# A change to a kernel

A Trainium2 kernel in raw Bass for eight cores. Each change is traced through the code before it is run; then its result is given, and at the end why.

## The inputs

The reference program's inputs, by name, type and shape, before any split over the cores:

~~~text
x: float32 [4, 256, 128]
ctx_1024: float32 [4, 512, 128]
L0_attn_wq: float32 [128, 8, 128]
L0_attn_wk: float32 [128, 8, 128]
L0_attn_wv: float32 [128, 8, 128]
L0_attn_wo: float32 [8, 128, 128]
L0_xattn_cos: float32 [512, 32]
L0_xattn_sin: float32 [512, 32]
L0_xattn_ln_lat_g: float32 [128]
L0_xattn_ln_lat_b: float32 [128]
L0_xattn_ln_ctx_g: float32 [128]
L0_xattn_ln_ctx_b: float32 [128]
L0_xattn_Wq: float32 [128, 1024]
L0_xattn_Wkv: float32 [128, 2048]
L0_xattn_Wo: float32 [1024, 128]
L0_xattn_bo: float32 [128]
L0_ffn_ln1_w: float32 [128]
L0_ffn_ln1_b: float32 [128]
L0_ffn_ln2_w: float32 [128]
L0_ffn_ln2_b: float32 [128]
L0_ffn_Wqkv: float32 [128, 384]
L0_ffn_bqkv: float32 [384]
L0_ffn_Wo: float32 [128, 128]
L0_ffn_bo: float32 [128]
L0_ffn_gate_W: float32 [128, 8]
L0_ffn_fc1_w: float32 [8, 512, 128]
L0_ffn_fc1_b: float32 [8, 512]
L0_ffn_fc2_w: float32 [8, 128, 512]
L0_ffn_fc2_b: float32 [8, 128]
~~~

## The kernel

This version passes the check below. Parts that the changes do not touch are left out, as marked.

~~~python
from collections import namedtuple
from contextlib import ExitStack
import numpy as np
import concourse.bass as bass
from concourse import mybir
F32 = mybir.dt.float32
F32R = mybir.dt.float32r
BF16 = mybir.dt.bfloat16
U32 = mybir.dt.uint32
ALU = mybir.AluOpType
ACT = mybir.ActivationFunctionType
AX = mybir.AxisListType
CORES = 8
P = 128
D = 128
B, S = 4, 256
NT = S // P
SC = 512
# ... lines 19 to 25 stand in the diff
FT = FF // P
EPS = 1e-5
MASKED = -1e30
CLIP_LO, CLIP_HI = float(np.exp(np.float32(-11.0))), float(np.exp(np.float32(11.0)))
C_ID, C_MASK, C_IOTA, C_LOW = 0, P, 3 * P, 3 * P + E
# ... lines 31 to 37 left out
def wait(eng, sem, n):
    if n > 0:
        eng.wait_ge(sem, n)
# ... lines 41 to 43 left out
def build(nc, ctx, a, out):
    def sb(name, shape, dt=F32):
        return ctx.enter_context(nc.sbuf_tensor(name, shape, dt))
    def sem(name):
        return ctx.enter_context(nc.semaphore(name))
    def sems(text):
        return [sem(n) for n in text.split()]
    PS = ctx.enter_context(nc.psum_tensor("PS", [P, 8, 512], F32))
    def bank(i):
        return PS[:, i, :]
    def mm3(pe, o, w_hi, w_lo, m_hi, m_lo, start=True, stop=True):
        pe.matmul(o, w_hi, m_hi, start=start, stop=False)
        pe.matmul(o, w_hi, m_lo, start=False, stop=False)
        return pe.matmul(o, w_lo, m_hi, start=False, stop=stop)
    def keep_clock(pe, n, o):
        for _ in range(n):
            pe.matmul(o, idle[:, 0:P], idle[:], start=True, stop=True)
    idle = sb("idle", [P, 512], BF16)
    const = sb("const", [P, N_CONST])
    ident = const[:, C_ID:C_ID + P]
# ... lines 64 to 83 left out
    cT_hi, cT_lo = sb("cT_hi", [P, SC], F32R), sb("cT_lo", [P, SC], F32R)
    lT = sb("lT", [P, S])
# ... lines 86 to 92 left out
    experts = arena_a[:, 0:E * N_EXP].rearrange("p (e n) -> p e n", e=E)
    aw_hi, aw_lo = sb("aw_hi", [P, AH * 256], F32R), sb("aw_lo", [P, AH * 256], F32R)
# ... lines 95 to 126 stand in the diff
    fmx, fden, frd = (sb(n, [P, 2, 4]) for n in ("fmx", "fden", "frd"))
# ... lines 128 to 141 left out
    in_const, in_xT, in_rope, in_ctx, in_vec, in_xtok, in_cs = sems(
# ... lines 143 to 149 left out
        return Norm(*(sem(f"{name}_{s}") for s in ("raw", "stats", "eps", "rstd", "out")),
                    sb(f"{name}_stat", [P, n, 6]), sb(f"{name}_mv", [P, n, 2]),
                    sb(f"{name}_r", [P, n]), n)
# ... lines 153 to 184 left out
    def ln2_rstd(pool, ln, i):
        pool.wait_ge(ln.eps, i + 1)
        pool.tensor_tensor(ln.r[:, i, :], ln.v[:, i, :], half[:, 0:NT], ALU.pow).then_inc(ln.rstd, 1)
    def ln2_apply(dve, ln, i, src, dst, tiles, done):
        dve.wait_ge(ln.rstd, i + 1)
        for t in range(tiles):
            dve.tensor_scalar(dst[:, t, :], src[:, t, :], ln.mv[:, t, 0:1], ln.r[:, i, t:t + 1],
                              ALU.subtract, ALU.mult).then_inc(done, 1)
    p_warm, p_mask, p_xT, p_idle, p_half, p_zero = sems("p_warm p_mask p_xT p_idle p_half p_zero")
    a_whi, a_wlo, a_whi2, a_wlo2, a_W, a_wvhi, a_wvlo, a_V, a_vsb = sems(
        "a_whi a_wlo a_whi2 a_wlo2 a_W a_wvhi a_wvlo a_V a_vsb")
    a_qk, a_rot, a_sum, a_S, a_max, a_exp, a_rden, a_prob, a_PT, a_pT, a_PV = sems(
# ... lines 197 to 204 stand in the diff
        "f_wq f_qb f_lb f_T f_act f_QK f_V f_hid f_std f_zero f_vsb m2_x2b")
    g_S, g_max, g_exp, g_rd, g_prob, g_PT, g_pTa, g_pTv, g_O, g_oT, g_Y = sems(
        "g_S g_max g_exp g_rd g_prob g_PT g_pTa g_pTv g_O g_oT g_Y")
# ... lines 208 to 237 stand in the diff
    AW_PARTS = [(0, 256), (256, 512), (512, 1024), (1024, 1536), (1536, 2048)]
# ... lines 239 to 242 left out
    with nc.Block() as block:
        @block.sync
        def _(sp):
            sp.dma_start(xT[:], a["xT"]).then_inc(in_xT, 16)
            def aw_part(c):
                sp.dma_start(aw[:, c * 512:(c + 1) * 512], a["a_w"][c]).then_inc(in_aw[c], 16)
            def xw_part(c):
                cs = slice(c * 512, c * 512 + 512)
                sp.dma_start(xw[:, cs], a["x_w"][:, cs]).then_inc(in_xw[c], 16)
            def wvo_part(g):
                sp.dma_start(awvo[:, g], a["a_wvo"][g]).then_inc(in_wvo[g], 16)
            aw_part(0)
            sp.dma_start(a_rope, a["a_rope"]).then_inc(in_rope, 16)
            aw_part(1)
            sp.dma_start(ctx_tok[:], a["ctx_tok"]).then_inc(in_ctx, 16)
            wvo_part(0)
# ... lines 259 to 268 stand in the diff
            sp.dma_start(x_tok[:], a["x_tok"]).then_inc(in_xtok, 16)
            sp.dma_start(rows[:], a["rows"]).then_inc(in_late, 16)
            sp.dma_start(x_wo[:], a["x_wo"]).then_inc(in_late, 16)
# ... lines 272 to 276 left out
            sp.wait_ge(a_PV, AH)
# ... lines 278 to 281 left out
            sp.wait_ge(out_done, 16)
# ... lines 283 to 301 stand in the diff
                for j in range(4):
# ... lines 303 to 306 left out
            keep_clock(pe, IDLE_START, bank(YB))
            for k in range(AH + 4):
                for u in ((0, 1) if k == 0 else (k + 1,)):
                    if u < AH:
# ... lines 311 to 313 left out
                        for j in range(2):
                            ws = slice(u * 256 + j * P, u * 256 + j * P + P)
# ... lines 316 to 347 left out
                if 0 <= u < AH:
# ... lines 349 to 355 left out
                    pe.matmul(s[:, S:3 * P], q[:, P:S], kk[:, P:S], start=False, stop=True,
                              skip_group_check=True).then_inc(a_S, 1)
                if k == 1:
                    pe.wait_ge(ln_c.out, CT)
                    for t in range(CT):
                        last = pe.transpose(PS[:, CB, t * P:(t + 1) * P], ctx_tok[:, t, :], ident)
                    last.then_inc(c_T, 1)
# ... lines 363 to 463 stand in the diff
                pe.wait_ge(ln_2.out, t + 1)
                last = pe.transpose(PS[:, TB, t * P:(t + 1) * P], norm[:, t, :], ident)
            last.then_inc(f_T, 1)
            keep_clock(pe, IDLE_T, bank(QK_BANK[0]))
# ... lines 468 to 473 left out
            def group_scores(g, p):
                pe.wait_ge(f_std, g + 1)
                wait(pe, g_exp, 4 * (g - 1) + 2 * p + 2)
                for hh in (2 * p, 2 * p + 1):
                    pe.matmul(PS[:, SB + hh, 0:S], ident16[:], mask16[:, 0:2, :], start=True, stop=False,
                              skip_group_check=True)
# ... lines 480 to 531 left out
            HB, EB, GB, TB, BB = 0, (2, 3, 7), 4, 5, 6
# ... lines 533 to 564 left out
        def _(act):
# ... lines 566 to 569 left out
            def split_aw(c):
                cs = slice(*AW_PARTS[c])
                act.wait_ge(in_aw[max(c - 1, 0)], 16)
                act.copy(aw_hi[:, cs], aw[:, cs]).then_inc(a_whi2, 1)
            act.wait_ge(in_const, 16)
            act.copy(ident16[:], ident).then_inc(p_mask, 1)
            for j in (0, 2):
                last = act.copy(mask16[:, j:j + 2, :].rearrange("p a b -> p (a b)"),
# ... lines 578 to 590 stand in the diff
                act.copy(wvo_hi[:], bank(WV)).then_inc(a_wvhi, 1)
            split_aw(2)
            act.wait_ge(c_neg, 1)
            for t in range(CT):
                act.activation(ctx_tok[:, t, :], ctx_tok[:, t, :], ACT.Identity, bias=c_mean[:, t:t + 1])\
                   .then_inc(c_sub, 1)
            for k in range(AH + 3):
# ... lines 598 to 618 left out
                if k == 0:
                    act.wait_ge(ln_c.rstd, 1)
                    act.wait_ge(p_zero, 1)
                    for t in range(CT):
                        act.wait_ge(c_sub, t + 1)
                        act.activation(ctx_tok[:, t, :], ctx_tok[:, t, :], ACT.Identity, bias=zero[:],
                                       scale=ln_c.r[:, t:t + 1]).then_inc(ln_c.out, 1)
                if k == 1:
                    act.wait_ge(c_T, 1)
                    act.wait_ge(in_vec, 16)
                    act.activation(cT[:], bank(CB), ACT.Identity, bias=vec[:, V_CTX + 1:V_CTX + 2],
                                   scale=vec[:, V_CTX:V_CTX + 1]).then_inc(c_act, 1)
                    act.wait_ge(c_act, 1)
                    act.copy(cT_hi[:], cT[:]).then_inc(c_hi, 1)
# ... lines 633 to 637 left out
                if c is not None:
# ... lines 639 to 680 stand in the diff
                           scale=vec[:, V_LN1:V_LN1 + 1]).then_inc(f_act, 1)
            def high(g):
                act.wait_ge(f_lb, 2)
                act.wait_ge(f_QK, g + 1)
                for j, cols in enumerate((slice(0, P), slice(P, 3 * P))):
                    act.activation(f_hi[:, g, cols], PS[:, QK_BANK[g], cols], ACT.Identity,
                                   bias=low_bias[:, j, g:g + 1], scale=const[:, C_LOW + j:C_LOW + j + 1])\
# ... lines 688 to 715 left out
            HB, TB = 0, 5
            act.wait_ge(d_T, 1)
            act.activation(nT[:], PS[:, TB, 0:P], ACT.Identity, bias=vec[:, V_LN2 + 1:V_LN2 + 2],
                           scale=vec[:, V_LN2:V_LN2 + 1]).then_inc(d_nT, 1)
# ... lines 720 to 729 left out
        def _(dve):
# ... lines 731 to 733 left out
            dve.tensor_tensor(xT_lo[:], xT[:], xT_hi[:].bitcast(F32), ALU.subtract).then_inc(p_xT, 1)
            def low_aw(c):
                cs = slice(*AW_PARTS[c])
                dve.tensor_tensor(aw_lo[:, cs], aw[:, cs], aw_hi[:, cs].bitcast(F32), ALU.subtract)\
                   .then_inc(a_wlo, 1)
            for c in range(2):
                cs = slice(*AW_PARTS[c])
                dve.wait_ge(in_aw[0], 16)
                dve.tensor_copy(aw_hi[:, cs], aw[:, cs]).then_inc(a_whi, 1)
# ... lines 743 to 763 stand in the diff
                    dve.wait_ge(a_S, u + 1)
                    s = bank(SB + u % 2)
                    dve.tensor_reduce(nmax[:, u % 2, 0:1], s[:, 0:S], AX.X, ALU.max, negate=True)
                    dve.tensor_reduce(nmax[:, u % 2, 1:2], s[:, S:3 * P], AX.X, ALU.max, negate=True)\
                       .then_inc(a_max, 1)
                u = k
                if u < AH:
                    dve.wait_ge(a_qk, u + 1)
                    dve.wait_ge(in_rope, 16)
                    wait(dve, a_S, u - 1)
                    raw = bank(QK + u % 2)
# ... lines 775 to 777 left out
                    for r in range(2):
                        to, fr = slice(64 * r, 64 * r + 64), slice(64 - 64 * r, 128 - 64 * r)
# ... lines 780 to 782 left out
                    last.then_inc(a_rot, 1)
                if k == 0:
# ... lines 785 to 788 left out
                    dve.tensor_scalar(c_mean[:], ln_c.mv[:, :, 0], -1.0, None, ALU.mult).then_inc(c_neg, 1)
                if k == 2:
# ... lines 791 to 797 stand in the diff
                    dve.reciprocal(rden[:, u % 2, :], den[:, u % 2, :]).then_inc(a_rden, 1)
                    dve.wait_ge(a_rden, u + 1)
                    wait(dve, a_PT, u - 1)
                    for i in range(2):
                        cols = slice(S * i, S + P * i)
                        dve.tensor_scalar(prob[:, u % 2, cols], PS[:, SB + u % 2, cols], rden[:, u % 2, i:i + 1],
                                          None, ALU.mult).then_inc(a_prob, 1)
                if k in (1, 4):
# ... lines 806 to 812 stand in the diff
            for t in range(NT):
                dve.tensor_tensor(total[:, t, :], total[:, t, :], x_tok[:, t, :], ALU.add).then_inc(ln_1.sum, 1)
# ... lines 815 to 841 stand in the diff
                   .then_inc(ln_2.sum, 1)
            ln2_stats(dve, ln_2, resid)
            ln2_apply(dve, ln_2, 0, resid, norm, NT, ln_2.out)
            ln2_apply(dve, ln_2, 1, resid, x2, 1, ln_2.first)
            SB, PT, VB, YB = 3, 0, 2, 7
# ... lines 847 to 854 left out
            def group_max(g, p):
                hs = slice(2 * p, 2 * p + 2)
# ... lines 857 to 859 left out
            def group_norm(g, p):
                hs = slice(2 * p, 2 * p + 2)
# ... lines 862 to 868 left out
            def values():
                dve.wait_ge(f_V, 1)
                dve.wait_ge(f_zero, 1)
                dve.tensor_tensor(fv[:, :, :, 0:FD],
                                  PS[:, VB, 0:S].rearrange("p (t h d) -> p t h d", t=NT, d=FD),
                                  rows[:, 2, :].rearrange("p (h d) -> p h d", d=FD).unsqueeze(1)
                                  .to_broadcast([P, NT, FH, FD]), ALU.add).then_inc(f_vsb, 1)
# ... lines 876 to 903 left out
            GB, BB, EB = 4, 6, (2, 3, 7)
# ... lines 905 to 929 left out
            for e in range(E):
                dve.wait_ge(e_Y, e + 1)
                dve.wait_ge(e_acc, e + 1)
                dve.scalar_tensor_tensor(acc[:, 0, :], PS[:, EB[e % 3], 0:D], gates[:, e:e + 1], acc[:, 0, :],
                                         ALU.mult, ALU.add).then_inc(e_acc, 1)
# ... lines 935 to 938 left out
        def _(pool):
            def low_aw(c):
                cs = slice(*AW_PARTS[c])
# ... lines 942 to 974 stand in the diff
            pool.memset(euler[:], float(np.e))
            pool.memset(ones[:], 1.0).then_inc(x_ones, 1)
            pool.wait_ge(p_half, 1)
            for k in range(AH + 3):
                if k == 1:
                    ln_rstd(pool, ln_c)
                if k < AH:
# ... lines 982 to 991 stand in the diff
                    c = POOL_XW[k]
                    cs = slice(XW_CHUNKS[c], XW_CHUNKS[c] + 512)
                    pool.wait_ge(x_whi, c + 1)
# ... lines 995 to 1020 stand in the diff
            pool.tensor_scalar(qk_bias[:, 0, :], vec[:, V_BQ:V_BQ + FG], FD ** -0.5, None, ALU.mult).then_inc(f_qb, 1)
            pool.tensor_copy(qk_bias[:, 1, :], vec[:, V_BK:V_BK + FG]).then_inc(f_qb, 1)
            pool.wait_ge(f_qb, 2)
            for j in range(2):
                pool.tensor_scalar(low_bias[:, j, :], qk_bias[:, j, :], const[:, C_LOW + j:C_LOW + j + 1], None,
                                   ALU.mult).then_inc(f_lb, 1)
# ... lines 1027 to 1033 stand in the diff
            pool.wait_ge(ln_2.first, 1)
            pool.tensor_tensor(resid[:, 0, :], x2[:, 0, :], rows[:, 1, :], ALU.add).then_inc(m2_x2b, 1)
# ... lines 1036 to 1038 left out
            pool.tensor_tensor(res3[:], x2[:, 0, :], x3[:, 0, :], ALU.add).then_inc(d_res, 1)
            ln_rstd(pool, ln_o)
def constants(h):
# ... lines 1042 to 1046 left out
    part = np.arange(P) % 32 // FD
# ... lines 1048 to 1057 left out
def kernel(**x):
    import concourse.bacc as bacc
    from concourse.bass_utils import run_bass_kernel_spmd
    x = {k: np.asarray(v) for k, v in x.items()}
    def tiles(v):
# ... lines 1063 to 1068 stand in the diff
    bqk = np.broadcast_to(bqk, (2 * FG, 4, 4, FD)).reshape(2 * FG, P).T
    f_wo = np.zeros((4, 32, FG, D), np.float32)
    f_wo[:, :FD] = x["L0_ffn_Wo"].reshape(FG, 4, FD, D).transpose(1, 2, 0, 3)
    fc1 = x["L0_ffn_fc1_w"].transpose(0, 2, 1)
# ... lines 1073 to 1080 stand in the diff
                                         x["L0_ffn_ln2_w"], x["L0_ffn_ln2_b"]], 1), bqk], 1),
        "rows": np.broadcast_to(np.stack([x["L0_xattn_bo"], x["L0_ffn_bo"],
                                          x["L0_ffn_bqkv"][2 * D:]])[None], (P, 3, D)),
# ... lines 1084 to 1091 stand in the diff
        "gate_w": x["L0_ffn_gate_W"],
        "fc2_b": x["L0_ffn_fc2_b"],
        "experts": np.concatenate([fc1, fc2, fb1], 2),
    }
    shared = {k: np.ascontiguousarray(v) for k, v in shared.items()}
    maps = []
    for core in range(CORES):
        b, h = divmod(core, 2)
        const, rope = constants(h)
        xs = x["x"][b].reshape(NT, P, D)[[h, 1 - h]]
# ... lines 1102 to 1117 left out
~~~

## The check

Each version is built for the chip and then run in the instruction-level simulator with its race detector on. The run must end, and the outputs must be finite and agree with the reference within bounds. A version can fail by a data race, a semaphore race, a deadlock, NaN or inf, wrong values, a read of memory that it has not written, or a refusal by the build. The simulator fills memory that was never written with NaN and refuses most reads of bytes that still belong to an earlier tile.

## Change 1, to the kernel above

~~~diff
--- before.py
+++ after.py
@@ -19,7 +19,8 @@
 CT = SC // P
 AH = 8
 XH, XD = 16, 64
-XP = XH // 2
+XQ = XH // 4
+XS = 2 * XQ
 FH, FD = 16, 8
 FG = FH // 4
 E, FF = 8, 512
@@ -95,32 +96,30 @@
     wvo_hi, wvo_lo = sb("wvo_hi", [P, 512], F32R), sb("wvo_lo", [P, 512], F32R)
     v_sb = sb("v_sb", [P, NT, AH * D])
     nmax, den, rden = (sb(n, [P, 2, 2]) for n in ("nmax", "den", "rden"))
-    krot = sb("krot", [P, 2, CT, 512])
-    k_t2 = sb("k_t2", [P, 2, 512])
-    k_term = sb("k_term", [P, 512])
-    x_cos = sb("x_cos", [P, CT, XD // 2])
-    x_sin = sb("x_sin", [P, CT, XD // 2])
-    x_sin2 = sb("x_sin2", [P, CT, 2, XD // 2])
+    kT = sb("kT", [P, XQ, 2, SC])
+    k_t2 = sb("k_t2", [P, 2, SC])
+    x_cos = sb("x_cos", [P, SC])
+    x_sin = sb("x_sin", [P, SC])
     arena_x = sb("arena_x", [P, 16 * 256])
     xw = arena_x[:, 0:2048]
-    xp = arena_x[:].rearrange("p (b i t n) -> p b i t n", b=2, i=2, t=CT)
+    xp = arena_x[:].rearrange("p (b i c n) -> p b i c n", b=2, i=4, c=2)
     xw_hi, xw_lo = sb("xw_hi", [P, 2048], F32R), sb("xw_lo", [P, 2048], F32R)
     xwq = sb("xwq", [P, XH * XD])
-    xv = sb("xv", [P, CT, XP, 2, XD])
-    kS = sb("kS", [P, 2, SC])
-    qS = sb("qS", [P, 2, S])
-    ones = sb("ones", [P, XD])
-    xs2 = sb("xs2", [P, 2, 2, S])
-    xs1 = sb("xs1", [P, 2, 2, S])
+    xv = sb("xv", [P, CT, XH, 2, 32])
+    qS = sb("qS", [P, 2, 2 * S])
+    ones = sb("ones", [P, 32])
+    xs = sb("xs", [P, 2, 4, S])
+    xs_b = sb("xs_b", [P, 4, S])
+    k_term = xs[:, 1].rearrange("p (a i) n -> p a (i n)", a=2)
     xrd = sb("xrd", [P, S])
     OT = v_sb[:].rearrange("p t (u n) -> p (t u) n", n=S)
-    x_wo = sb("x_wo", [P, XP, D])
+    x_wo = sb("x_wo", [P, 2 * XQ, D])
     f_wqk = sb("f_wqk", [P, 2 * FG * P])
     f_wv = sb("f_wv", [P, D])
     f_wo = sb("f_wo", [P, FG, D])
     fT = sb("fT", [P, S])
     f_hi, f_st = sb("f_hi", [P, FG, 3 * P], F32R), sb("f_st", [P, FG, 3 * P], F32R)
-    fv = xv[:].rearrange("p t u i d -> p (t u i d)")[:, 0:NT * FH * 32]\
+    fv = xv[:].rearrange("p t h a d -> p (t h a d)")[:, 0:NT * FH * 32]\
         .rearrange("p (t h d) -> p t h d", t=NT, h=FH)
     fs = arena_x[:, 0:2048].rearrange("p (b h n) -> p b h n", b=2, h=4)
     fpT = arena_x[:, 2048:4096].rearrange("p (b j n) -> p b j n", b=2, j=8)
@@ -197,8 +196,8 @@
         "a_qk a_rot a_sum a_S a_max a_exp a_rden a_prob a_PT a_pT a_PV")
     c_neg, c_sub, c_T, c_act, c_hi, c_lo = sems("c_neg c_sub c_T c_act c_hi c_lo")
     l_T, l_act, l_res, m_x1b = sems("l_T l_act l_res m_x1b")
-    x_sinp, x_whi, x_wlo, x_ones, x_kv, x_kvout, x_t1, x_t2, x_pt, x_ksum, x_T, x_kT = sems(
-        "x_sinp x_whi x_wlo x_ones x_kv x_kvout x_t1 x_t2 x_pt x_ksum x_T x_kT")
+    x_whi, x_wlo, x_ones, x_kv, x_kvout, x_kprod, x_pt, x_ksum = sems(
+        "x_whi x_wlo x_ones x_kv x_kvout x_kprod x_pt x_ksum")
     x_Q, x_qT, x_S, x_exp, x_clip, x_s2, x_s1, x_O, x_D, x_rd, x_on, x_Y = sems(
         "x_Q x_qT x_S x_exp x_clip x_s2 x_s1 x_O x_D x_rd x_on x_Y")
     f_wq, f_qb, f_lb, f_T, f_act, f_QK, f_V, f_hid, f_std, f_zero, f_vsb, m2_x2b = sems(
@@ -208,30 +207,28 @@
     d_x3, d_res, d_T, d_nT, d_G, d_gl, d_top, d_ti, d_tf, d_w, d_e, d_one, d_g, d_gT, d_gTs, d_B = sems(
         "d_x3 d_res d_T d_nT d_G d_gl d_top d_ti d_tf d_w d_e d_one d_g d_gT d_gTs d_B")
     e_H, e_gelu, e_Y, e_acc = sems("e_H e_gelu e_Y e_acc")
-    KV = [("key", 0, 0), ("key", 0, 1), ("key", 0, 2), ("key", 0, 3), ("key", 1, 0), ("key", 1, 1),
-          ("key", 1, 2), ("key", 1, 3)] + [("value", n // CT, n % CT) for n in range(2 * CT)]
-    KV_BANK = [2] * 7 + [7, 0] * 3 + [7, 7, 7]
+    KV = [("key", 0, 0), ("key", 0, 1), ("key", 1, 0), ("key", 1, 1), ("value", 0, 0), ("value", 0, 1),
+          ("value", 0, 2), ("key", 2, 0), ("value", 0, 3), ("key", 2, 1), ("value", 1, 0), ("value", 1, 1),
+          ("key", 3, 0), ("value", 1, 2), ("key", 3, 1), ("value", 1, 3)]
+    KV_BANK = [2] * 7 + [7, 0, 1, 2, 0, 7, 0, 2, 0]
     KV_MID = {8: 6, 9: 8}
     KV_END = {2: 0, 3: 1, 4: 2, 5: 3, 6: 4, 7: 5, 8: 7, 9: 9, 10: 10}
     KV_NORM, KV_LATE = range(11, 15), range(15, 16)
+    KV_DVE = [j for j, (kind, n, _) in enumerate(KV) if kind == "key" and n >= 2]
+    KV_ACT = [j for j in range(len(KV)) if j not in KV_DVE]
     XK, XV = 0, 1024
     XW_CHUNKS = [XK, XK + 512, XV, XV + 512]
-    ROPE_DVE = [(0, 3), (1, 0), (1, 1)]
-    ROPE_POOL = [(0, 0), (0, 1), (0, 2), (1, 2), (1, 3)]
-    ROTATED = [(0, 0), (0, 1), (0, 2), (0, 3), (1, 0), (1, 2), (1, 1), (1, 3)]
-    POOL_ROPE = {4: ((0, 0), (0, 1)), 5: ((0, 2),), 6: ((1, 0), (1, 1)), 7: ((1, 2), (2, 0)), 8: ((2, 1), (2, 2))}
+    POOL_ROPE = {4: ((0, 0), (0, 1)), 5: ((0, 2),), 6: ((0, 3), (0, 4)), 7: ((0, 5), (1, 0)), 8: ((1, 1),),
+                 9: ((1, 2), (1, 3)), 10: ((1, 4), (1, 5))}
     POOL_XW = {1: 0, 3: 1, 5: 2, 8: 3}
-    def q_bank(u):
-        return 0 if u == 1 else 2
-    def sum_bank(u):
-        return 2 if u == XP - 1 else 7
-    def out_bank(u):
-        return 3 if u == XP - 1 else 7
-    def rotated(g, st):
-        return ROTATED.index((g, st)) + 1
-    def kv_column(j):
-        kind, g, _ = KV[j]
-        return (XK if kind == "key" else XV) + 512 * g
+    def out_bank(n):
+        return (7, 2)[n % 2]
+    def query_place(n, part):
+        return (1 - part, 0) if n == 0 else (1, part * S)
+    def kv_columns(j):
+        kind, n, part = KV[j]
+        return slice(XK + 256 * n + P * part, XK + 256 * n + P * part + P) if kind == "key" else \
+            slice(XV + 512 * n, XV + 512 * n + 512)
     IDLE_START, IDLE_LN1, IDLE_LN2, IDLE_T, IDLE_S, IDLE_LN3 = 10, 4, 10, 3, 6, 8
     COPY_ACT = (0, 1)
     QK_BANK = (0, 1, 2, 7)
@@ -259,10 +256,10 @@
             xw_part(0)
             aw_part(2)
             xw_part(1)
+            aw_part(3)
+            wvo_part(1)
             sp.dma_start(x_cos[:], a["x_cos"]).then_inc(in_cs, 16)
             sp.dma_start(x_sin[:], a["x_sin"]).then_inc(in_cs, 16)
-            aw_part(3)
-            wvo_part(1)
             xw_part(2)
             xw_part(3)
             sp.dma_start(xwq[:], a["x_w"][:, 2048:3072]).then_inc(in_late, 16)
@@ -283,19 +280,29 @@
         @block.tensor
         def _(pe):
             QK, CB, SB, PT, YB, WV = 0, 2, 3, 5, 6, 7
+            def drained(j):
+                if j in KV_DVE:
+                    pe.wait_ge(x_kprod, KV_DVE.index(j) + 1)
+                else:
+                    pe.wait_ge(x_kvout, KV_ACT.index(j) + 1)
             def kv_tile(j):
                 pe.wait_ge(c_lo, 1)
-                pe.wait_ge(x_wlo, XW_CHUNKS.index(kv_column(j)) + 1)
+                if j in KV_LATE:
+                    pe.wait_ge(x_qT, 2)
+                ws = kv_columns(j)
+                pe.wait_ge(x_wlo, XW_CHUNKS.index(ws.start // 512 * 512) + 1)
                 earlier = [i for i in range(j) if KV_BANK[i] == KV_BANK[j]]
                 if earlier:
-                    pe.wait_ge(x_kvout, earlier[-1] + 1)
+                    drained(earlier[-1])
                 elif KV_BANK[j] == WV:
                     pe.wait_ge(a_vsb, 4)
-                elif KV_BANK[j] == QK:
-                    pe.wait_ge(a_rot, AH - 1)
-                t = slice(KV[j][2] * P, KV[j][2] * P + P)
-                ws = slice(kv_column(j), kv_column(j) + 512)
-                mm3(pe, bank(KV_BANK[j]), cT_hi[:, t], cT_lo[:, t], xw_hi[:, ws], xw_lo[:, ws]).then_inc(x_kv, 1)
+                elif KV_BANK[j] in (QK, QK + 1):
+                    pe.wait_ge(a_rot, AH - 1 + KV_BANK[j] - QK)
+                if KV[j][0] == "key":
+                    mm3(pe, bank(KV_BANK[j]), xw_hi[:, ws], xw_lo[:, ws], cT_hi[:], cT_lo[:]).then_inc(x_kv, 1)
+                else:
+                    t = slice(KV[j][2] * P, KV[j][2] * P + P)
+                    mm3(pe, bank(KV_BANK[j]), cT_hi[:, t], cT_lo[:, t], xw_hi[:, ws], xw_lo[:, ws]).then_inc(x_kv, 1)
             def value_output_weights(g):
                 pe.wait_ge(in_wvo[g], 16)
                 wait(pe, a_vsb, 2 * g)
@@ -363,101 +370,102 @@
                     value_output_weights(0)
                 if k in KV_END:
                     kv_tile(KV_END[k])
-            YB, TB, QB, SB, OB = 0, 1, 2, 3, 7
-            def keys_T(u):
-                pe.wait_ge(x_ksum, CT * (u // 4 + 1))
-                wait(pe, x_kT, u)
-                for st in range(CT):
-                    last = pe.transpose(PS[:, TB, st * P:(st + 1) * P],
-                                        krot[:, u // 4, st, (u % 4) * P:(u % 4 + 1) * P], ident)
-                last.then_inc(x_T, 1)
+            YB, QB, SB = 0, 1, 3
             for j in KV_NORM:
                 kv_tile(j)
-            keys_T(0)
-            keep_clock(pe, IDLE_LN1, bank(SB))
-            pe.wait_ge(x_kvout, 7)
+            drained(9)
             for t in range(NT):
                 pe.wait_ge(ln_1.out, t + 1)
                 last = pe.transpose(PS[:, QB, t * P:(t + 1) * P], norm[:, t, :], ident)
             last.then_inc(l_T, 1)
-            def queries(u):
+            def queries(n):
                 pe.wait_ge(l_act, 1)
                 pe.wait_ge(in_late, LATE)
-                if u == 1:
-                    pe.wait_ge(x_kvout, 1 + max(j for j in KV_NORM if KV_BANK[j] == q_bank(u)))
+                wait(pe, x_qT, 2 * n)
+                wait(pe, x_rd, n - 1)
+                for part in range(2):
+                    w = (2 * n + part) * P
+                    b, c = query_place(n, part)
+                    if (n, part) == (0, 1):
+                        drained(13)
+                    pe.matmul(PS[:, b, c:c + S], xwq[:, w:w + P], lT[:],
+                              start=True, stop=True, skip_group_check=True).then_inc(x_Q, 1)
+            def scores(s):
+                n, j = s // 2, s % 2
+                pe.wait_ge(x_ksum, 2 * n + 2)
+                if s == 0:
+                    pe.wait_ge(l_res, 1)
+                wait(pe, x_exp, 2 * s)
+                for c in range(2):
+                    ks = slice((2 * j + c) * P, (2 * j + c + 1) * P)
+                    for part in range(2):
+                        pe.wait_ge(x_qT, 2 * n + 1 + part)
+                        for i in range(4):
+                            r = slice(32 * i, 32 * i + 32)
+                            last = pe.matmul(PS[:, SB + i, c * S:(c + 1) * S], kT[r, n, part, ks],
+                                             qS[r, n % 2, part * S:(part + 1) * S], start=(part == 0),
+                                             stop=(part == 1), skip_group_check=True)
+                last.then_inc(x_S, 1)
+            def denominators(n):
+                pe.wait_ge(x_ones, 1)
+                pe.wait_ge(x_qT, 2 * min(n + 1, XQ - 1) + 2)
+                wait(pe, x_rd, n)
+                if n < XQ - 1:
+                    pe.wait_ge(x_s1, 2 * n + 2)
                 else:
-                    wait(pe, x_qT, u)
-                pe.matmul(PS[:, q_bank(u), 0:S], xwq[:, u * P:(u + 1) * P], lT[:],
-                          start=True, stop=True).then_inc(x_Q, 1)
-            def scores(u, j):
-                pe.wait_ge(x_kT, u + 1)
-                pe.wait_ge(x_qT, u + 1)
-                wait(pe, x_exp, 2 * u + j - 1)
-                if u == 0 and j == 1:
-                    pe.wait_ge(l_res, 1)
+                    pe.wait_ge(x_s2, 4 * n + 2)
+                for i in range(4):
+                    last = pe.matmul(PS[32 * i:32 * i + 32, QB, 0:S], ones[:], xs[:, n % 2, i, :],
+                                     start=True, stop=(n < XQ - 1), skip_group_check=True)
+                if n == XQ - 1:
+                    pe.wait_ge(x_clip, 2 * XS)
+                    for c in range(2):
+                        for i in range(4):
+                            last = pe.matmul(PS[32 * i:32 * i + 32, QB, 0:S], ones[:], xp[:, 1, i, c, :],
+                                             start=False, stop=(c == 1), skip_group_check=True)
+                last.then_inc(x_D, 1)
+            def values(s):
+                n, j = s // 2, s % 2
+                pe.wait_ge(x_clip, 2 * s + 2)
+                pe.wait_ge(x_kvout, len(KV_ACT))
+                pe.wait_ge(x_kprod, len(KV_DVE))
+                wait(pe, x_on, 2 * n - 2)
                 for c in range(2):
-                    st = 2 * j + c
-                    for i in range(2):
-                        r = slice(64 * i, 64 * i + 64)
-                        last = pe.matmul(PS[:, SB + 2 * j + i, c * S:(c + 1) * S], kS[r, u % 2, st * P:(st + 1) * P],
-                                         qS[r, u % 2, :], start=True, stop=True, skip_group_check=True)
-                last.then_inc(x_S, 1)
-            def denominators(u):
-                if u == XP - 1:
-                    pe.wait_ge(x_clip, 2 * u + 2)
-                else:
-                    pe.wait_ge(x_s1, u + 1)
-                pe.wait_ge(x_ones, 1)
-                parts = CT if u == XP - 1 else 1
-                for st in range(parts):
-                    for i in range(2):
-                        p = xp[:, u % 2, i, st, :] if u == XP - 1 else xs1[:, u % 2, i, :]
-                        last = pe.matmul(PS[64 * i:64 * i + 64, sum_bank(u), S:2 * S], ones[:], p,
-                                         start=(st == 0), stop=(st == parts - 1), skip_group_check=True)
-                last.then_inc(x_D, 1)
-            def pair_sums(u):
-                if sum_bank(u) != OB:
-                    denominators(u)
-                pe.wait_ge(x_clip, 2 * u + 2)
-                pe.wait_ge(x_kvout, len(KV))
-                if out_bank(u) == OB:
-                    wait(pe, x_on, u)
-                else:
-                    pe.wait_ge(x_exp, 2 * XP)
-                for st in range(CT):
-                    for i in range(2):
-                        last = pe.matmul(PS[64 * i:64 * i + 64, out_bank(u), 0:S], xv[:, st, u, i, :],
-                                         xp[:, u % 2, i, st, :], start=(st == 0), stop=(st == CT - 1),
-                                         skip_group_check=True)
+                    for part in range(2):
+                        for i in range(4):
+                            last = pe.matmul(PS[32 * i:32 * i + 32, out_bank(n), part * S:(part + 1) * S],
+                                             xv[:, 2 * j + c, 4 * n + i, part, :], xp[:, s % 2, i, c, :],
+                                             start=(j == 0 and c == 0 and part == 0), stop=(j == 1 and c == 1),
+                                             skip_group_check=True)
                 last.then_inc(x_O, 1)
-                if sum_bank(u) == OB:
-                    denominators(u)
-            queries(0)
-            queries(1)
-            scores(0, 0)
-            scores(0, 1)
-            for k in range(XP + 2):
-                if k + 1 < XP:
-                    keys_T(k + 1)
-                if k + 2 < XP:
-                    queries(k + 2)
-                if 0 < k < XP:
-                    scores(k, 0)
-                    scores(k, 1)
-                if k == 0:
-                    for j in KV_LATE:
-                        kv_tile(j)
-                u = k - 1
-                if 0 <= u < XP:
-                    pair_sums(u)
-                u = k - 2
-                if u >= 0:
-                    pe.wait_ge(x_kvout, len(KV))
+            def outputs(n):
+                pe.wait_ge(x_kvout, len(KV_ACT))
+                for part in range(2):
+                    u = 2 * n + part
                     pe.wait_ge(x_on, u + 1)
                     for t in range(NT):
                         last = pe.matmul(PS[:, YB, t * D:(t + 1) * D], OT[:, u, t * P:(t + 1) * P], x_wo[:, u, :],
-                                         start=(u == 0 and t == 0), stop=(u == XP - 1), skip_group_check=True)
-                    last.then_inc(x_Y, 1)
+                                         start=(u == 0 and t == 0), stop=(u == 2 * XQ - 1), skip_group_check=True)
+                last.then_inc(x_Y, 1)
+            queries(0)
+            for s in range(XS + 1):
+                if s < XS:
+                    scores(s)
+                if s == 0:
+                    for j in KV_LATE:
+                        kv_tile(j)
+                    queries(1)
+                if s % 2 == 1 and 1 < s // 2 + 1 < XQ:
+                    queries(s // 2 + 1)
+                if s == XS:
+                    denominators(XQ - 1)
+                if s > 0:
+                    values(s - 1)
+                if s % 2 == 0 and 0 < s < XS:
+                    denominators(s // 2 - 1)
+                if s % 2 == 1 and s >= 3:
+                    outputs((s - 3) // 2)
+            outputs(XQ - 1)
             TB, VB, SB, PT, OB, YB = 7, 2, 3, 0, 2, 7
             keep_clock(pe, IDLE_LN2, bank(TB))
             for t in range(NT):
@@ -578,13 +586,15 @@
                                 const[:, C_MASK:C_MASK + 2 * P])
             last.then_inc(p_mask, 1)
             def kv_out(j):
-                kind, g, st = KV[j]
+                kind, n, st = KV[j]
+                if j in KV_DVE:
+                    return
                 act.wait_ge(x_kv, j + 1)
                 if kind == "key":
-                    act.copy(krot[:, g, st, :], bank(KV_BANK[j])).then_inc(x_kvout, 1)
+                    act.copy(kT[:, n, st, :], bank(KV_BANK[j])).then_inc(x_kvout, 1)
                 else:
-                    act.copy(xv[:, st, 4 * g:4 * g + 4, :, :],
-                             bank(KV_BANK[j]).rearrange("p (u i d) -> p u i d", u=4, i=2)).then_inc(x_kvout, 1)
+                    act.copy(xv[:, st, 8 * n:8 * n + 8, :, :],
+                             bank(KV_BANK[j]).rearrange("p (h a d) -> p h a d", h=8, a=2)).then_inc(x_kvout, 1)
             CB, SB, PT, WV = 2, 3, 5, 7
             def high_wvo(g):
                 act.wait_ge(a_W, g + 1)
@@ -639,42 +649,36 @@
                     cs = slice(XW_CHUNKS[c], XW_CHUNKS[c] + 512)
                     act.wait_ge(in_xw[XW_CHUNKS[c] // 512], 16)
                     act.copy(xw_hi[:, cs], xw[:, cs]).then_inc(x_whi, 1)
-            TB, QB, SB = 1, 2, 3
+            QB, SB = 1, 3
             for j in KV_NORM:
                 kv_out(j)
-            def keys_copy(u):
-                act.wait_ge(x_T, u + 1)
-                wait(act, x_S, 2 * u - 2)
-                act.copy(kS[:, u % 2, :], PS[:, TB, :]).then_inc(x_kT, 1)
-            def queries_copy(u):
-                act.wait_ge(x_Q, u + 1)
-                wait(act, x_S, 2 * u - 2)
-                act.copy(qS[:, u % 2, :], PS[:, q_bank(u), 0:S]).then_inc(x_qT, 1)
-            keys_copy(0)
+            def queries_copy(n, parts):
+                act.wait_ge(x_Q, 2 * n + parts.stop)
+                wait(act, x_S, 2 * n - 2)
+                w = (parts.stop - parts.start) * S
+                b, c = query_place(n, parts.start)
+                act.copy(qS[:, n % 2, parts.start * S:parts.stop * S], PS[:, b, c:c + w])\
+                    .then_inc(x_qT, parts.stop - parts.start)
             act.wait_ge(l_T, 1)
             act.activation(lT[:], PS[:, QB, 0:S], ACT.Identity, bias=vec[:, V_LAT + 1:V_LAT + 2],
                            scale=vec[:, V_LAT:V_LAT + 1]).then_inc(l_act, 1)
-            queries_copy(0)
-            queries_copy(1)
-            for k in range(XP):
-                def exps(j):
-                    act.wait_ge(x_S, 2 * k + j + 1)
-                    wait(act, x_O, k - 1)
-                    wait(act, x_s2, 2 * (k - 2) + j + 1)
-                    act.activation(xp[:, k % 2, :, 2 * j:2 * j + 2, :].rearrange("p i t n -> p i (t n)"),
-                                   PS[:, SB + 2 * j:SB + 2 * j + 2, :], ACT.Exp, scale=XD ** -0.5).then_inc(x_exp, 1)
-                if k == 0:
-                    exps(0)
-                if k + 1 < XP:
-                    keys_copy(k + 1)
-                if k > 0:
-                    exps(0)
-                exps(1)
-                if k == 0:
+            queries_copy(0, slice(0, 1))
+            queries_copy(0, slice(1, 2))
+            for s in range(XS):
+                for m in range(2):
+                    act.wait_ge(x_S, s + 1)
+                    wait(act, x_O, s - 1)
+                    if s >= 2:
+                        act.wait_ge(x_s2, 2 * (s - 2) + m + 1)
+                    act.activation(xp[:, s % 2, 2 * m:2 * m + 2, :, :].rearrange("p i c n -> p (i c n)"),
+                                   PS[:, SB + 2 * m:SB + 2 * m + 2, :].rearrange("p a n -> p (a n)"),
+                                   ACT.Exp, scale=XD ** -0.5).then_inc(x_exp, 1)
+                if s == 0:
                     for j in KV_LATE:
                         kv_out(j)
-                if k + 2 < XP:
-                    queries_copy(k + 2)
+                    queries_copy(1, slice(0, 2))
+                if s % 2 == 1 and 1 < s // 2 + 1 < XQ:
+                    queries_copy(s // 2 + 1, slice(0, 2))
             TB, SB, PT, OB = 7, 3, 0, 2
             act.wait_ge(f_T, 1)
             act.activation(fT[:], PS[:, TB, 0:S], ACT.Identity, bias=vec[:, V_LN1 + 1:V_LN1 + 2],
@@ -743,21 +747,14 @@
                 dve.wait_ge(a_whi, c + 1)
                 low_aw(c)
             QK, SB, YB, WV = 0, 3, 6, 7
-            half_swap = "p (g a i) -> p g a i"
-            def key_rope(m):
-                g, st = ROPE_DVE[m]
-                raw = krot[:, g, st, :].rearrange(half_swap, g=8, a=2)
-                dve.wait_ge(x_kvout, KV.index(("key", g, st)) + 1)
-                dve.wait_ge(x_sinp, 2)
-                if m >= 2:
-                    dve.wait_ge(x_ksum, rotated(*ROPE_DVE[m - 2]))
-                dve.tensor_tensor(k_t2[:, m % 2, :].rearrange(half_swap, g=8, a=2), raw[:, :, ::-1, :],
-                                  x_sin2[:, st, :, :].unsqueeze(1).to_broadcast([P, 8, 2, XD // 2]),
-                                  ALU.mult).then_inc(x_t1, 1)
-                dve.wait_ge(x_t1, m + 1)
-                dve.tensor_tensor(raw, raw,
-                                  x_cos[:, st, :].unsqueeze(1).unsqueeze(1).to_broadcast([P, 8, 2, XD // 2]),
-                                  ALU.mult).then_inc(x_t2, 1)
+            def key_products(n, part):
+                j = KV.index(("key", n, part))
+                dve.wait_ge(x_kv, j + 1)
+                dve.wait_ge(in_cs, 32)
+                raw = bank(KV_BANK[j])
+                dve.tensor_tensor(kT[:, n, part, :], raw, x_cos[:], ALU.mult)
+                wait(dve, x_ksum, 2 * n - 1 + part if n > 2 else 0)
+                dve.tensor_tensor(k_t2[:, part, :], raw, x_sin[:], ALU.mult).then_inc(x_kprod, 1)
             for k in range(AH + 3):
                 u = k - 2
                 if 0 <= u < AH:
@@ -791,7 +788,7 @@
                     dve.wait_ge(c_hi, 1)
                     dve.tensor_tensor(cT_lo[:], cT[:], cT_hi[:].bitcast(F32), ALU.subtract).then_inc(c_lo, 1)
                 if k == AH + 1:
-                    key_rope(0)
+                    key_products(2, 0)
                 u = k - 2
                 if 0 <= u < AH:
                     dve.wait_ge(a_exp, 2 * u + 2)
@@ -806,7 +803,7 @@
                     dve.wait_ge(a_wvhi, k // 4 + 1)
                     dve.tensor_tensor(wvo_lo[:], bank(WV), wvo_hi[:].bitcast(F32), ALU.subtract).then_inc(a_wvlo, 1)
                 if k == AH + 2:
-                    key_rope(1)
+                    key_products(2, 1)
             dve.wait_ge(a_PV, AH)
             dve.wait_ge(in_xtok, 16)
             total = PS[:, YB, 0:NT * D].rearrange("p (t d) -> p t d", t=NT)
@@ -815,27 +812,33 @@
             ln2_stats(dve, ln_1, total)
             ln2_apply(dve, ln_1, 0, total, norm, NT, ln_1.out)
             dve.tensor_copy(resid[:], total).then_inc(l_res, 1)
-            YB, TB, QB, OB = 0, 1, 2, 7
-            key_rope(2)
-            for k in range(XP + 1):
-                def clip(j):
-                    dve.wait_ge(x_exp, 2 * k + j + 1)
-                    p = xp[:, k % 2, :, 2 * j:2 * j + 2, :].rearrange("p i t n -> p i (t n)")
-                    dve.tensor_scalar(p, p, CLIP_LO, CLIP_HI, ALU.max, ALU.min).then_inc(x_clip, 1)
-                if k < XP:
-                    clip(0)
-                    clip(1)
-                if k == XP - 1:
+            YB, QB = 0, 1
+            for part in range(2):
+                key_products(3, part)
+            def clip(s, m):
+                dve.wait_ge(x_exp, 2 * s + m + 1)
+                p = xp[:, s % 2, 2 * m:2 * m + 2, :, :].rearrange("p i c n -> p (i c n)")
+                dve.tensor_scalar(p, p, CLIP_LO, CLIP_HI, ALU.max, ALU.min).then_inc(x_clip, 1)
+            def normalise(n, pieces):
+                dve.wait_ge(x_D, n + 1)
+                dve.reciprocal(xrd[:], PS[:, QB, 0:S]).then_inc(x_rd, 1)
+                dve.wait_ge(x_rd, n + 1)
+                dve.wait_ge(x_O, 2 * n + 2)
+                w = 2 // pieces
+                for part in range(0, 2, w):
+                    dve.tensor_tensor(OT[:, 2 * n + part:2 * n + part + w, :],
+                                      PS[:, out_bank(n), part * S:(part + w) * S]
+                                      .rearrange("p (w n) -> p w n", w=w),
+                                      xrd[:].unsqueeze(1).to_broadcast([P, w, S]), ALU.mult).then_inc(x_on, w)
+            for s in range(XS):
+                if s % 2 == 1 and s >= 3:
+                    normalise((s - 3) // 2, 1)
+                for m in range(2):
+                    clip(s, m)
+                if s == XS - 2:
                     ln2_apply(dve, ln_1, 1, resid, x1, NT, ln_1.first)
-                u = k - 1
-                if 0 <= u < XP:
-                    dve.wait_ge(x_D, u + 1)
-                    wait(dve, x_on, u)
-                    dve.reciprocal(xrd[:], PS[:, sum_bank(u), S:2 * S]).then_inc(x_rd, 1)
-                    dve.wait_ge(x_rd, u + 1)
-                    dve.wait_ge(x_O, u + 1)
-                    dve.tensor_tensor(OT[:, u, :], PS[:, out_bank(u), 0:S], xrd[:], ALU.mult).then_inc(x_on, 1)
-            dve.wait_ge(x_Y, XP)
+            normalise(XQ - 1, 2)
+            dve.wait_ge(x_Y, XQ)
             dve.wait_ge(m_x1b, 1)
             for t in range(NT):
                 dve.tensor_tensor(resid[:, t, :], PS[:, YB, t * D:(t + 1) * D], x1[:, t, :], ALU.add)\
@@ -942,33 +945,26 @@
                 pool.wait_ge(a_whi2, c - 1)
                 pool.tensor_tensor(aw_lo[:, cs], aw[:, cs], aw_hi[:, cs].bitcast(F32), ALU.subtract)\
                     .then_inc(a_wlo2, 1)
-            def key_sum(m):
-                g, st = ROPE_DVE[m]
-                pool.wait_ge(x_t2, m + 1)
-                pool.tensor_tensor(krot[:, g, st, :], krot[:, g, st, :], k_t2[:, m % 2, :], ALU.add)\
-                    .then_inc(x_ksum, 1)
-            def key_rope_part(n, part):
-                g, st = ROPE_POOL[n]
-                half_swap = "p (g a i) -> p g a i"
-                raw = krot[:, g, st, :].rearrange(half_swap, g=8, a=2)
-                if part == 0:
-                    pool.wait_ge(x_kvout, KV.index(("key", g, st)) + 1)
-                    pool.wait_ge(x_sinp, 2)
-                    if n:
-                        pool.wait_ge(x_ksum, rotated(*ROPE_POOL[n - 1]))
-                    pool.tensor_tensor(k_term[:].rearrange(half_swap, g=8, a=2), raw[:, :, ::-1, :],
-                                       x_sin2[:, st, :, :].unsqueeze(1).to_broadcast([P, 8, 2, XD // 2]),
-                                       ALU.mult).then_inc(x_pt, 1)
-                elif part == 1:
-                    pool.wait_ge(x_pt, 2 * n + 1)
-                    pool.tensor_tensor(raw, raw, x_cos[:, st, :].unsqueeze(1).unsqueeze(1)
-                                       .to_broadcast([P, 8, 2, XD // 2]), ALU.mult).then_inc(x_pt, 1)
+            def key_rope(n, part):
+                raw_a, raw_b = kT[:, n, 0, :], kT[:, n, 1, :]
+                if part in (0, 1):
+                    pool.wait_ge(x_kvout, KV_ACT.index(KV.index(("key", n, part))) + 1)
+                    pool.wait_ge(in_cs, 32)
+                    wait(pool, x_ksum, 2 * n - part)
+                    pool.tensor_tensor(k_term[:, part, :], kT[:, n, part, :], x_sin[:], ALU.mult).then_inc(x_pt, 1)
+                elif part in (2, 3):
+                    pool.wait_ge(x_pt, 4 * n + part - 1)
+                    pool.tensor_tensor(kT[:, n, part - 2, :], kT[:, n, part - 2, :], x_cos[:], ALU.mult)\
+                        .then_inc(x_pt, 1)
                 else:
-                    pool.wait_ge(x_pt, 2 * n + 2)
-                    pool.tensor_tensor(krot[:, g, st, :], krot[:, g, st, :], k_term[:], ALU.add).then_inc(x_ksum, 1)
-            def key_rope(n):
-                for part in range(3):
-                    key_rope_part(n, part)
+                    pool.wait_ge(x_pt, 4 * n + 4)
+                    key_sums(n, part - 4, k_term)
+            def key_sums(n, which, term):
+                if which == 0:
+                    pool.tensor_tensor(kT[:, n, 1, :], kT[:, n, 1, :], term[:, 0, :], ALU.add).then_inc(x_ksum, 1)
+                else:
+                    pool.tensor_tensor(kT[:, n, 0, :], kT[:, n, 0, :], term[:, 1, :], ALU.subtract)\
+                        .then_inc(x_ksum, 1)
             pool.memset(idle[:], 0.0).then_inc(p_idle, 1)
             pool.memset(half[:], -0.5).then_inc(p_half, 1)
             pool.memset(zero[:], 0.0).then_inc(p_zero, 1)
@@ -982,10 +978,6 @@
                     pool.wait_ge(a_rot, k + 1)
                     pool.tensor_tensor(rot[:, k % 2, 0, :], rot[:, k % 2, 0, :], rot[:, k % 2, 1, :], ALU.add)\
                         .then_inc(a_sum, 1)
-                if k == 2:
-                    pool.wait_ge(in_cs, 32)
-                    pool.tensor_scalar(x_sin2[:, :, 0, :], x_sin[:], -1.0, None, ALU.mult).then_inc(x_sinp, 1)
-                    pool.tensor_copy(x_sin2[:, :, 1, :], x_sin[:]).then_inc(x_sinp, 1)
                 if k > 0 and aw_step(k) is not None:
                     low_aw(aw_step(k))
                 if k in POOL_XW:
@@ -995,26 +987,28 @@
                     pool.tensor_tensor(xw_lo[:, cs], xw[:, cs], xw_hi[:, cs].bitcast(F32), ALU.subtract)\
                         .then_inc(x_wlo, 1)
                 for n, part in POOL_ROPE.get(k, ()):
-                    key_rope_part(n, part)
-            key_sum(0)
+                    key_rope(n, part)
             ln2_rstd(pool, ln_1, 0)
-            key_sum(1)
-            key_rope(3)
-            key_sum(2)
-            key_rope_part(4, 0)
-            for k in range(XP - 1):
-                if k == 3:
+            for n in range(2, XQ):
+                pool.wait_ge(x_kprod, 2 * (n - 2) + 2)
+                for which in range(2):
+                    key_sums(n, which, k_t2)
+            for s in range(XS - 1):
+                n, j = s // 2, s % 2
+                if s == 3:
                     ln2_rstd(pool, ln_1, 1)
-                wait(pool, x_s1, k)
-                for j in range(2):
-                    pool.wait_ge(x_clip, 2 * k + j + 1)
-                    p = xp[:, k % 2, :, 2 * j:2 * j + 2, :]
-                    pool.tensor_tensor(xs2[:, j], p[:, :, 0, :], p[:, :, 1, :], ALU.add).then_inc(x_s2, 1)
-                pool.wait_ge(x_s2, 2 * k + 2)
-                wait(pool, x_D, k - 1)
-                pool.tensor_tensor(xs1[:, k % 2], xs2[:, 0], xs2[:, 1], ALU.add).then_inc(x_s1, 1)
-                if k < 2:
-                    key_rope_part(4, k + 1)
+                for m in range(2):
+                    hs = slice(2 * m, 2 * m + 2)
+                    pool.wait_ge(x_clip, 2 * s + m + 1)
+                    wait(pool, x_D, n - 1)
+                    to = xs[:, n % 2, hs, :] if j == 0 else xs_b[:, hs, :]
+                    pool.tensor_tensor(to, xp[:, s % 2, hs, 0, :], xp[:, s % 2, hs, 1, :], ALU.add).then_inc(x_s2, 1)
+                if j == 1:
+                    for m in range(2):
+                        hs = slice(2 * m, 2 * m + 2)
+                        pool.wait_ge(x_s2, 2 * s + m + 1)
+                        pool.tensor_tensor(xs[:, n % 2, hs, :], xs[:, n % 2, hs, :], xs_b[:, hs, :], ALU.add)\
+                            .then_inc(x_s1, 1)
             pool.wait_ge(in_vec, 16)
             pool.wait_ge(in_late, LATE)
             pool.tensor_scalar(f_wqk[:, 0:FG * P], f_wqk[:, 0:FG * P], FD ** -0.5, None, ALU.mult).then_inc(f_wq, 1)
@@ -1027,7 +1021,7 @@
             pool.wait_ge(ln_1.first, NT)
             pool.wait_ge(in_late, LATE)
             pool.tensor_tensor(x1[:], x1[:], rows[:, 0:1, :].to_broadcast([P, NT, D]), ALU.add).then_inc(m_x1b, 1)
-            pool.wait_ge(x_O, XP)
+            pool.wait_ge(x_O, XS)
             pool.memset(fv[:], 0.0).then_inc(f_zero, 1)
             for i in range(2):
                 ln2_rstd(pool, ln_2, i)
@@ -1063,6 +1057,9 @@
         return v.reshape(-1, P, v.shape[-1]).transpose(1, 0, 2)
     wqk = np.concatenate([x["L0_attn_wq"], x["L0_attn_wk"]], 2).reshape(D, 4, 512).transpose(1, 0, 2)
     wkv = x["L0_xattn_Wkv"]
+    def halves(w):
+        return w.reshape(D, XQ, 4, 2, XD // 2).transpose(0, 1, 3, 2, 4).reshape(D, XH * XD)
+    x_wo = x["L0_xattn_Wo"].reshape(XQ, 4, 2, 32, D).transpose(1, 3, 0, 2, 4).reshape(P, 2 * XQ, D)
     qk = x["L0_ffn_Wqkv"][:, :2 * D].reshape(D, 2 * FG, 4, 1, FD)
     qk = np.broadcast_to(qk, (D, 2 * FG, 4, 4, FD)).reshape(D, 2 * FG * P)
     bqk = x["L0_ffn_bqkv"][:2 * D].reshape(2 * FG, 4, 1, FD)
@@ -1073,8 +1070,8 @@
     fc2 = x["L0_ffn_fc2_w"].reshape(E, D, FT, P).transpose(0, 3, 2, 1).reshape(E, P, FT * D)
     fb1 = x["L0_ffn_fc1_b"].reshape(E, FT, P).transpose(0, 2, 1)
     shared = {
-        "x_cos": x["L0_xattn_cos"].reshape(CT, P, XD // 2).transpose(1, 0, 2),
-        "x_sin": x["L0_xattn_sin"].reshape(CT, P, XD // 2).transpose(1, 0, 2),
+        "x_cos": np.tile(x["L0_xattn_cos"].T, (4, 1)),
+        "x_sin": np.tile(x["L0_xattn_sin"].T, (4, 1)),
         "vec": np.concatenate([np.stack([x["L0_xattn_ln_ctx_g"], x["L0_xattn_ln_ctx_b"],
                                          x["L0_xattn_ln_lat_g"], x["L0_xattn_ln_lat_b"],
                                          x["L0_ffn_ln1_w"], x["L0_ffn_ln1_b"],
@@ -1084,8 +1081,8 @@
         "a_w": wqk,
         "a_wvo": np.stack([x["L0_attn_wv"].transpose(2, 1, 0).reshape(D, 2, 4, D),
                            x["L0_attn_wo"].transpose(1, 0, 2).reshape(D, 2, 4, D)], 2).transpose(1, 0, 2, 3, 4),
-        "x_w": np.concatenate([wkv, x["L0_xattn_Wq"]], 1),
-        "x_wo": tiles(x["L0_xattn_Wo"]),
+        "x_w": np.concatenate([halves(wkv[:, :XH * XD]), wkv[:, XH * XD:], halves(x["L0_xattn_Wq"])], 1),
+        "x_wo": x_wo,
         "f_wqk": qk,
         "f_wv": x["L0_ffn_Wqkv"][:, 2 * D:],
         "f_wo": f_wo.reshape(P, FG, D),
~~~

### Trace

1. Hunks in order.
- Constants: XP goes; XQ=4 and XS=8 come.
- Buffers: kT replaces krot; kS, x_sin2, xs1 and xs2 go; k_term becomes a view of `xs[:, 1]`; xs_b is new; xp, xv, qS, ones, x_cos and x_sin are reshaped.
- Semaphores: x_kprod is new; x_sinp, x_t1, x_t2, x_T and x_kT go.
- Tables: KV, KV_BANK, KV_DVE, KV_ACT, POOL_ROPE, query_place, out_bank.
- SP: the x_cos and x_sin loads move later.
- PE: drained, kv_tile, queries, scores, denominators, values, outputs.
- ACT: kv_out, queries_copy, exps.
- DVE: key_products, clip, normalise.
- Pool: key_rope, key_sums and the pair sums.
- Host: weight permutation, x_wo and the cosine tables.

2. Space. The old changed buffers total 16384+4096+2048+512+512+1024+4096+2048+256+4096+4096 = 39168 bytes. The new ones total 16384+4096+2048+2048+4096+128+8192+4096 = 41088. Growth is 1920 bytes; the total cannot be formed from the printed lines.

3. Do the counts in `drained` name the right drain? Banks by j are 0-6:2, 7:7, 8:0, 9:1, 10:2, 11:0, 12:7, 13:0, 14:2, 15:0. KV_DVE=[7,9,12,14]; KV_ACT=[0..6,8,10,11,13,15].
- j=8 waits a_rot 7 (last even head, u=6); j=9 waits a_rot 8 (u=7); j=7 waits a_vsb 4.
- j=10 waits x_kvout 7; j=11 waits 8; j=12 waits x_kprod 1; j=13 waits x_kvout 10; j=14 waits 9.
- j=15 waits x_qT 2 and x_kvout 11.
Each is the drain of the preceding tile in that bank. The ACT calls to `kv_out` inside the k loop are partly left out.

4. Rope on Pool, n=0: parts 0 and 1 write k_term from raw a and b (x_pt 1, 2). Part 2 waits x_pt 1 before overwriting a; part 3 waits 2 before overwriting b; parts 4 and 5 wait 4. The result is b·cos + a·sin and a·cos − b·sin. For n=1, part 0 waits x_ksum 2. Part 1 waits only 1, though the reader of `k_term[:, 1]` is increment 2. Is that short? The same queue has already passed the wait for 2 in part 0, so it closes.

5. Rope on DVE: `key_products(2, 0)` at k=9 waits x_kv 8, issued by PE at k=8. `(2, 1)` waits x_kv 10, issued at k=9. For n=3, `2 * n - 1 + part` is 5 and 6, exactly the sums that read `k_t2[:, 0]` and `k_t2[:, 1]` for n=2. Pool waits x_kprod 2, then 4. VectorE is a strict FIFO in the Trainium skill's PSUM page, so the second product's increment also covers the first.
Cycle? Pool's n=2 sums sit behind only ln2_rstd, whose DVE producers precede key_products(3). No cycle.

6. k_term shares `xs[:, 1]`. Pool first writes it as a sum at s=2. That waits x_clip 5, hence x_exp 5, hence x_S 3, hence `scores(2)`, which waited x_ksum 4, the last k_term read. It is ordered.

7. Scores: row tile i takes partitions 32i..32i+31 and writes bank 3+i. The PSUM page warns that different row tiles must not share a bank; here each has its own, 3 to 6. part 0 starts and part 1 adds in the same columns. c=1's start clears bits only after c=0's group is complete. s=0 waits l_res for bank 6; later trips wait x_exp 2s, covering all four banks.

8. Bank 1. The transposes wait x_kprod 2 (j=9). queries(0) part 0 waits l_act; part 1 goes to bank 0 after x_kvout 11. denominators(0) waits x_qT 4, so queries(1) has been copied. queries(2) waits x_rd 1; denominators(1) waits x_qT 6; queries(3) waits x_rd 2; denominators(2) waits x_qT 8; denominators(3) waits x_rd 3. All are ordered.
qS slots: the copy for n=2 waits x_S 2, for n=3 x_S 4.

9. Values: column tiles 32i write banks 7 and 2. The start at j=c=part=0 clears the whole bank in that quadrant; part 1's first matmul finds its bits clear and overwrites, the idiom the PSUM page gives. x_kprod 4 frees banks 7 and 2. n=2 waits x_on 2, n=3 waits x_on 4. The increment by w=2 matches.

10. Denominators: n<3 waits x_s1 2n+2. n=3 waits x_s2 14; Pool's s=0..6 gives exactly 14, then x_clip 16 covers `xp[:, 1]` of s=7. xs slots: n=2 waits x_D 1 and n=3 waits x_D 2.
xs_b at s=3 has no direct wait on the s=1 addition that reads it. Could they overlap? clip(3,0) follows normalise(0), which waits x_D 1, behind x_s1 2. At s=5 the chain is x_D 2 and x_s1 4. Ordered.

11. The old `wait(dve, x_on, u)` before the reciprocal is gone. Is xrd overwritten under its reader? normalise(1) waits x_D 2 from PE s=4; PE passed outputs(0) at s=3, which waited x_on 2. The later ones go through outputs(1) and outputs(2) likewise, with x_on 4 and 6.

12. xp reuse: ACT at s=2 waits x_O 1 and x_s2 1, 2; at s=7 x_O 6 and x_s2 11, 12. Writing xp over xw at s=0 follows x_S 1, and PE's j=10 has already waited x_wlo 4.

13. Deadlock at a middle trip, s=3: PE scores(3) needs x_exp 6. queries(2) needs x_rd 1, from DVE normalise(0), which needs x_D 1 and x_O 2, both from PE s=2. values(2) needs x_clip 6, before that normalise on DVE. outputs(0) needs x_on 2. No cycle. Last trip: denominators(3), values(7), normalise(3) in two pieces (x_on 7, 8), outputs(3) waits 7 and 8, and DVE waits x_Y 4. PE gives four. Pool's fv memset waits x_O 8.

14. Bank 0 for outputs waits x_kvout 12. Bank 7 for the keep_clock afterwards is free since outputs(2) waited x_on 6.

15. Layout: `halves` puts columns at 256n+128·half+32i+d, as kv_columns and queries read them. x_wo lands on partition 32i+d, index 2n+part, matching OT. The x_cos table needs a 2-D input (512, 32). Pool touches no PSUM; DVE's new operations take one PSUM input each.

16. Weighing: no printed access stays unordered and no count misses. The riskiest are xs_b and xrd reuse, closed through x_D behind x_s1 and through outputs' x_on waits. The forecast is a pass, with residual risk in left-out lines and the space total.

Verdict before the run: it passes the check (chance of passing: 85 in 100).

### Result

The version passed the check.

## Why change 1 passed

A near version failed with a data race:

~~~text
PsumBankConflict: PSUM bank conflict (core 0): Activation READ(PS) and the earlier PE WRITE(PS) both use PSUM bank 1, partitions 0-31, and nothing orders them: the earlier instruction is PE instruction #203 and engine Activation is only synchronized with PE instructions through #202.
Prior Instruction I-428 :  PE Matmult out=[dt.float32@PS_set+768:[[4096, 128], [1, 256]]] in=[dt.float32@lT_set:[[256, 128], [1, 256]], dt.float32@xwq_set+128:[[1024, 128], [1, 128]]] start_tensor_calc=True stop_tensor_calc=True tile_size=(128, 128) tile_position=(0, 0)  update:S[x_Q]++1
[cut]
~~~

From that version to this one:

~~~diff
--- before.py
+++ after.py
@@ -224,4 +224,6 @@
     def out_bank(n):
         return (7, 2)[n % 2]
+    def query_place(n, part):
+        return (1 - part, 0) if n == 0 else (1, part * S)
     def kv_columns(j):
         kind, n, part = KV[j]
@@ -286,4 +288,6 @@
             def kv_tile(j):
                 pe.wait_ge(c_lo, 1)
+                if j in KV_LATE:
+                    pe.wait_ge(x_qT, 2)
                 ws = kv_columns(j)
                 pe.wait_ge(x_wlo, XW_CHUNKS.index(ws.start // 512 * 512) + 1)
@@ -382,5 +386,8 @@
                 for part in range(2):
                     w = (2 * n + part) * P
-                    pe.matmul(PS[:, QB, part * S:(part + 1) * S], xwq[:, w:w + P], lT[:],
+                    b, c = query_place(n, part)
+                    if (n, part) == (0, 1):
+                        drained(13)
+                    pe.matmul(PS[:, b, c:c + S], xwq[:, w:w + P], lT[:],
                               start=True, stop=True, skip_group_check=True).then_inc(x_Q, 1)
             def scores(s):
@@ -649,6 +656,8 @@
                 act.wait_ge(x_Q, 2 * n + parts.stop)
                 wait(act, x_S, 2 * n - 2)
-                cs = slice(parts.start * S, parts.stop * S)
-                act.copy(qS[:, n % 2, cs], PS[:, QB, cs]).then_inc(x_qT, parts.stop - parts.start)
+                w = (parts.stop - parts.start) * S
+                b, c = query_place(n, parts.start)
+                act.copy(qS[:, n % 2, parts.start * S:parts.stop * S], PS[:, b, c:c + w])\
+                    .then_inc(x_qT, parts.stop - parts.start)
             act.wait_ge(l_T, 1)
             act.activation(lT[:], PS[:, QB, 0:S], ACT.Identity, bias=vec[:, V_LAT + 1:V_LAT + 2],
~~~

Query group 0 is the tightest place. Its two halves are copied separately: `queries_copy(0, slice(0, 1))` starts once `x_Q` is 1, while PE may already be writing the other half.

In the near version both halves went to bank `QB` = 1. The message's write starts at `PS_set+768`, which is bank 1, column 256, with weights from `xwq_set+128`: part 1. Activation was ordered only through PE #202, so it could read bank 1 during #203. The columns differ, but both the message and the Trainium skill's page "PSUM — Partial Sum Buffer" judge by bank and partitions.

Here `query_place` returns bank 1 for part 0 and bank 0 for part 1. Bank 0 is entered only after `drained(13)`, that is `x_kvout` 11. The late tile j=15, also in bank 0, waits `x_qT` 2, so it cannot write under ACT's copy of part 1. `queries(1)` returns to bank 1 after the same count. For n of 1 and above, both halves share bank 1 safely, since a single copy waits `x_Q` 2n+2.

The other reuses hold through printed waits, among them `denominators` on `x_qT` and `x_rd`, `values` on `x_on` and `x_kprod`, and `drained` per bank.

On a chip. No chip run of this version is shown, and a pass in the simulator leaves that open.

The trace in hindsight. The forecast was right, but the pass's tightest point was only half reasoned. Steps 3 and 8 record the `x_qT` 2 wait of j=15 and part 1 in bank 0 after `x_kvout` 11. Neither asks what ACT reads in bank 1 meanwhile, and step 8's "All are ordered" leaves out `queries(1)`, which waits `x_qT` 2.

Step 5 is false in "sit behind only ln2_rstd": on Pool the rope parts of n=0 and n=1, up to k=10 in `POOL_ROPE`, also precede the n=2 sums. They wait for ACT copies of earlier key tiles, so no cycle follows.

Steps 3 and 2 rested partly on left-out lines: the ACT calls of `kv_out` and the space total. The pass settles these for the build and the simulator.

To carry over. When a copy of one half of a PSUM bank may start on its own count, check whether the matmul of the other half can still write that bank; if the half moves to another bank, check both the previous and the next user of that bank.
